# A change to a kernel

A Trainium2 kernel in raw Bass. Each change is traced through the code before it is run; then its result is given, and at the end why.

## The inputs

From the reference program:

~~~python
kernel_name = 'mk_flamingo_gated_d1_seqx_r4_d77ec5'
~~~

The reference program's inputs, by name, type and shape:

~~~text
x: float32 [4, 512, 512]
itok_BxS_13_99985: int32 [4, 512]
ctx_2048: float32 [4, 512, 512]
g_xattn: float32 [1]
g_ffn: float32 [1]
L0_ffn_w_gate: float32 [2048, 512]
L0_ffn_w_up: float32 [2048, 512]
L0_ffn_w_down: float32 [512, 2048]
~~~

## The kernel

This version passes the check below. Parts that the changes do not touch are left out, as marked.

~~~python
from contextlib import ExitStack
import concourse.bass as bass
from concourse import mybir
F32 = mybir.dt.float32
F32R = mybir.dt.float32r
BF16 = mybir.dt.bfloat16
I32 = mybir.dt.int32
I8 = mybir.dt.int8
ALU = mybir.AluOpType
ACT = mybir.ActivationFunctionType
AX_X = mybir.AxisListType.X
P = 128
T = 2048
D = 512
F = 2048
E = 4
NT = T // P
DC = D // P
FC = F // P
NQ = F // 512
VOCAB = 25000
PER_EXPERT = VOCAB // E
NI = NT + E - 1
N_LEAD = NT - 3
LAST_ORDER = (0, 2, 1, 3)
LN_EPS = 1e-5
Q_EPS = 1e-5
QB = 128.0
MAGIC = 12582912.0
HAD_SCALE = float(F) ** -0.5
C_ID, C_H, C_TRI, C_ONE, C_IOTA = 0, P, 2 * P, 3 * P, 4 * P
C_TOK, C_ROW = 5 * P, 5 * P + NT
C_PART, C_N = 5 * P + 2 * NT, 5 * P + 2 * NT + 4
def ds(i, n=1):
    return bass.ds(i, n)
class Steps:
    def __init__(self, eng, sem, base=0):
        self.eng, self.sem, self.base, self.n = eng, sem, base, 0
    def did(self, ins):
        ins.then_inc(self.sem, 1)
        self.n += 1
        return self.n
    def wait(self, number=None):
        self.eng.wait_ge(self.sem, self.base + (self.n if number is None else number))
def gated_moe_bitnet_kernel(nc, x, ids, ctxt, wgate, wup, wdown, gates, consts, out):
    with ExitStack() as persistent:
        def sb(name, shape, dt, stack=persistent):
            return stack.enter_context(nc.sbuf_tensor(name, shape, dt))
        def sem(name):
            return persistent.enter_context(nc.semaphore(name))
        cst = sb("cst", [P, C_N], F32)
        ident = cst[:, C_ID:C_ID + P]
        had = cst[:, C_H:C_H + P]
        xs = sb("xs", [P, NT, D], F32)
        wq = sb("wq", [P, 3, DC * F], BF16)
# ... lines 56 to 120 left out
        place_e = sb("place_e", [P, NT], F32, early)
        base_mask = sb("base_mask", [P, NT], F32, early)
        cut_mask = sb("cut_mask", [P, 3, 4], F32, early)
        weight = sb("weight", [P, NI], F32, early)
        tile_tab = sb("tile_tab", [P, NI], I32, early)
        exp_tab = sb("exp_tab", [P, NI], I32, early)
        early.close()
        late = ExitStack()
        xqT = sb("xqT", [P, 2, DC, P], BF16, late)
        sg = sb("sg", [P, 2, 512], F32, late)
        prod = sb("prod", [P, 2, FC, P], F32, late)
        bfly = sb("bfly", [P, FC, P], F32, late)
        mixed = sb("mixed", [P, 2, 3, FC // 2, P], F32, late)
        mT = sb("mT", [P, NQ, 4, P], F32, late)
        neg_had = sb("neg_had", [P, P], F32, late)
        y = sb("y", [P, 2, F], F32, late)
        yq = sb("yq", [P, 2, F], BF16, late)
        y8 = sb("y8", [P, 2, 512], I8, late)
        yqT = sb("yqT", [P, NQ, 4, P], BF16, late)
        ymax_part = sb("ymax_part", [P, 2, 4], F32, late)
        ymax = sb("ymax", [P, 2], F32, late)
        yamax = sb("yamax", [P, 2], F32, late)
        yrec = sb("yrec", [P, 2], F32, late)
        yqs = sb("yqs", [P, 2], F32, late)
        out_s = sb("out_s", [P, NT], F32, late)
        res = sb("res", [P, 2, D], F32, late)
        late.close()
        bank = [persistent.enter_context(nc.psum_tensor(f"bank{b}", [P, 512], F32)) for b in range(8)]
        ps_xT, ps_h, ps_aT, ps_y, ps_rank, ps_order, ps_wsum = (bank[b] for b in (0, 1, 2, 3, 4, 5, 6))
        ps_y_last = bank[4]
        ps_gate, ps_up, ps_mT, ps_had, ps_down = bank[0], (bank[1], bank[2]), (bank[3], bank[5]), bank[4], (bank[6], bank[7])
        end_had = (ps_had, ps_up[0])
        in_ids, in_small, in_gate = sem("in_ids"), sem("in_small"), sem("in_gate")
        in_slot = [sem(f"in_slot{c}") for c in range(4)]
        gathered = [sem(f"gathered{t}") for t in range(7)]
        dve_step, pool_step, act_step = sem("dve_step"), sem("pool_step"), sem("act_step")
        member_set, rank_done, picks_set, order_done, order_set = map(
            sem, ("member_set", "rank_done", "picks_set", "order_done", "order_set"))
        tables_set, tanh_done = sem("tables_set"), sem("tanh_done")
        ct_hi_set, ct_lo_set = sem("ct_hi_set"), sem("ct_lo_set")
        stats_set, rstd_set, xn_set = sem("stats_set"), sem("rstd_set"), sem("xn_set")
        xT_done, xT_hi_set, xT_lo_set = sem("xT_done"), sem("xT_hi_set"), sem("xT_lo_set")
        h_done, sil_set, act_set = sem("h_done"), sem("sil_set"), sem("act_set")
        aT_done, aT_hi_set, aT_lo_set = sem("aT_done"), sem("aT_hi_set"), sem("aT_lo_set")
        y_done, item_done = sem("y_done"), sem("item_done")
        wabs_set, wsum_done = sem("wabs_set"), sem("wsum_done")
        wclip_set, wq_set = sem("wclip_set"), sem("wq_set")
        fstats_set, frstd_set, xq_set = sem("fstats_set"), sem("frstd_set"), sem("xq_set")
        xamax_set, factors_set, xn2_set, xqs_set, xround_set = map(
            sem, ("xamax_set", "factors_set", "xn2_set", "xqs_set", "xround_set"))
        factor_c_set = sem("factor_c_set")
        pick_tile_set, row_picks_set = sem("pick_tile_set"), sem("row_picks_set")
        xrec_set, yamax_set, yrec_set = map(sem, ("xrec_set", "yamax_set", "yrec_set"))
        xqT_set = sem("xqT_set")
        gate_done, up_done, sg_set, prod_set = sem("gate_done"), sem("up_done"), sem("sg_set"), sem("prod_set")
        mixed_set, mT_done, mT_set = sem("mixed_set"), sem("mT_done"), sem("mT_set")
        had_done, y_set = sem("had_done"), sem("y_set")
        yqs_set, yround_set, yq_set, yq_end_set = map(
            sem, ("yqs_set", "yround_set", "yq_set", "yq_end_set"))
        down_done, res_set, sum_done = sem("down_done"), sem("res_set"), sem("sum_done")
        neg_had_set, yq_end_act = sem("neg_had_set"), sem("yq_end_act")
        yqT_set = [sem(f"yqT_set{m}") for m in range(NQ)]
        stored = [sem("stored0"), sem("stored1")]
        res_free = sem("res_free")
        block = persistent.enter_context(nc.Block())
        W_DRAM = (wgate, wup, wdown)
        @block.sync
        def _(sp):
            sp.dma_start(idt[:, :], ids).then_inc(in_ids, 16)
            sp.dma_start(cst[:, :], consts).then_inc(in_small, 16)
            sp.dma_start(gate_in[:, :], gates).then_inc(in_gate, 16)
            for e in range(E):
                sp.dma_start(stage[:, e, :], ctxt[:, e, :]).then_inc(in_slot[e], 16)
            for w in range(3):
                for c in range(4):
                    if w == 0:
                        sp.wait_ge(ct_lo_set, c + 1)
                    else:
                        sp.wait_ge(wq_set, 4 * (w - 1) + c + 1)
                    sp.dma_start(stage[:, c, :], W_DRAM[w][:, c, :]).then_inc(in_slot[c], 16)
            sp.wait_ge(wq_set, 9)
            def turn_x(t):
                sp.wait_ge(xq_set, t + 1)
                if t >= 2:
                    sp.wait_ge(up_done, NQ * (t - 1))
                sp.dma_start_transpose(xqT[:, t % 2, :, :], xq[:, t % 2, :]).then_inc(xqT_set, 16)
            def turn_y(t, m):
                if t == NT - 2:
                    sp.wait_ge((yq_end_set, yq_end_act)[m // 2], m % 2 + 1)
                elif t == NT - 1:
                    sp.wait_ge((yq_end_set, yq_end_act)[m % 2], 2 + m // 2 + 1)
                else:
                    sp.wait_ge(yq_set, t * NQ + (m + 1))
                if t >= 1:
                    sp.wait_ge(down_done, (t - 1) * NQ + (m + 1))
                sp.dma_start_transpose(yqT[:, m, :, :], yq[:, t % 2, 512 * m:512 * (m + 1)]).then_inc(yqT_set[m], 16)
            turn_x(0)
            for t in range(NT + 1):
                if t >= 4:
                    turn_y(t - 4, 3)
                if t >= 3:
                    turn_y(t - 3, 0)
                    turn_y(t - 3, 1)
                if t + 1 < NT:
                    turn_x(t + 1)
                if t >= 3:
                    turn_y(t - 3, 2)
            turn_y(NT - 3, 3)
            for t in (NT - 2, NT - 1):
                for m in range(NQ):
                    turn_y(t, m)
        @block.gpsimd
        def _(pool):
            nc.gpsimd.memset(neg_half[:, :], -0.5).then_inc(pool_step, 1)
            nc.gpsimd.nop().then_inc(res_free, 1)
            nc.gpsimd.nop().then_inc(res_free, 1)
            pool.wait_ge(order_set, 1)
            n = 1
            def gather(t):
                pool.indirect_dma_start(out=xs[:, t, :], out_offset=None, in_=x,
                                        in_offset=bass.IndirectOffsetOnAxis(ap=order[:, t:t + 1], axis=0),
                                        bounds_check=T - 1).then_inc(gathered[min(t, 6)], 16)
            def item_scale(k, n):
                b = k % 2
                pool.wait_ge(stats_set, k + 1)
                nc.gpsimd.tensor_scalar(item_var[:, b:b + 1], item_mv[:, b, 1:2], 1.0, LN_EPS, ALU.mult,
                                        ALU.add).then_inc(pool_step, 1)
                pool.wait_ge(pool_step, n + 1)
                nc.gpsimd.tensor_tensor(item_rstd[:, b:b + 1], item_var[:, b:b + 1], neg_half[:, :],
                                        ALU.pow).then_inc(rstd_set, 1)
                return n + 1
# ... lines 252 to 268 left out
            def ffn_scale(t, n):
                b = t % 2
                pool.wait_ge(fstats_set, t + 1)
                nc.gpsimd.tensor_scalar(ffn_var[:, b:b + 1], ffn_mv[:, b, 1:2], 1.0, LN_EPS, ALU.mult,
                                        ALU.add).then_inc(pool_step, 1)
                pool.wait_ge(pool_step, n + 1)
                nc.gpsimd.tensor_tensor(ffn_rstd[:, b:b + 1], ffn_var[:, b:b + 1], neg_half[:, :],
# ... lines 276 to 280 left out
            def x_int_scale(t):
                b = t % 2
                pool.wait_ge(xrec_set, t + 1)
                nc.gpsimd.tensor_scalar(xqs[:, b:b + 1], xrec[:, b:b + 1], QB, 1.0, ALU.mult,
                                        ALU.mult).then_inc(xqs_set, 1)
            def y_int_scale(t):
                b = t % 2
                pool.wait_ge(yamax_set, t + 1)
                nc.gpsimd.tensor_scalar(out_s[:, t:t + 1], yamax[:, b:b + 1], down_c[:, :], 1.0, ALU.mult, ALU.mult)
                pool.wait_ge(yrec_set, t + 1)
                nc.gpsimd.tensor_scalar(yqs[:, b:b + 1], yrec[:, b:b + 1], up_s[:, t:t + 1], QB, ALU.mult,
                                        ALU.mult).then_inc(yqs_set, 1)
            def ffn_factors(t):
                b = t % 2
                pool.wait_ge(xamax_set, t + 1)
                if t >= 2:
                    pool.wait_ge(sg_set, NQ * (t - 1))
                nc.gpsimd.tensor_scalar(gate_s[:, b:b + 1], xamax[:, b:b + 1], gate_c[:, :], 1.0, ALU.mult, ALU.mult)
                nc.gpsimd.tensor_scalar(up_s[:, t:t + 1], xamax[:, b:b + 1], up_c[:, :], 1.0, ALU.mult,
                                        ALU.mult).then_inc(factors_set, 1)
            def half_sum(t):
                b = t % 2
                pool.wait_ge(mixed_set, t + 1)
                pool.dma_start(mixed[:, b, 0, :, :], mixed[:, b, 2, :, :], accum_op=ALU.add).then_inc(sum_done, 16)
            n = ffn_scale(0, n)
            n = ffn_scale(1, n)
            pool.wait_ge(factor_c_set, 1)
            ffn_factors(0)
            for t in range(NT + 4):
# ... lines 310 to 314 left out
                if t >= 4:
                    r = t - 4
                    pool.wait_ge(res_set, r + 1)
                    pool.indirect_dma_start(out=out, in_=res[:, r % 2, :], in_offset=None,
                                            out_offset=bass.IndirectOffsetOnAxis(ap=order[:, r:r + 1], axis=0),
# ... lines 320 to 330 left out
        def _(pe):
            def f32_transposes(bank_, src, done):
                for c in range(4):
                    last = nc.tensor.transpose(bank_[:, c * P:(c + 1) * P], src(c), ident)
                last.then_inc(done, 1)
# ... lines 336 to 339 left out
            nc.tensor.matmul(ps_order[:, 64:128], cst[:, C_ONE:C_ONE + P], m, start=True,
                             stop=True).then_inc(rank_done, 1)
            pe.wait_ge(row_picks_set, 1)
            for half in range(2):
# ... lines 344 to 351 left out
            def spin(count):
                for _ in range(count):
                    nc.tensor.matmul(bank[7][:, :], spin_w, spin_x, start=True, stop=True)
            def expert_of(k):
                return pe.value_load(exp_tab[0:1, ds(k)], min_val=0, max_val=E - 1)
            def product(bank_, lhs_hi, lhs_lo, e, done):
                last = None
                for c in range(DC):
                    cols = slice(c * P, (c + 1) * P)
                    for n, (l, r) in enumerate(((lhs_hi, ct_hi), (lhs_hi, ct_lo), (lhs_lo, ct_hi))):
                        last = nc.tensor.matmul(bank_[:, :], l[:, cols], r[:, ds(e * DC + c), :],
                                                start=(c == 0 and n == 0), stop=(c == DC - 1 and n == 2))
                last.then_inc(done, 1)
            def x_transposes(k, b):
                pe.wait_ge(xn_set, k + 1)
                f32_transposes(ps_xT, lambda c: xn[:, b, c * P:(c + 1) * P], xT_done)
# ... lines 368 to 376 left out
            def a_transposes(k):
                pe.wait_ge(act_set, k + 1)
                f32_transposes(ps_aT, lambda c: act[:, c * P:(c + 1) * P], aT_done)
            def down_product(k, bank_=ps_y):
                e = expert_of(k)
                pe.wait_ge(aT_hi_set, k + 1)
                pe.wait_ge(aT_lo_set, k + 1)
                product(bank_, aT_hi[:, :], aT_lo[:, :], e, y_done)
# ... lines 385 to 394 left out
            def round_(w, last=False):
                for i in range(6):
                    k = w * 6 + (i + 1)
                    up_product(k, (i + 1) % 2)
                    if not (last and i == 5):
                        x_transposes(k + 1, i % 2)
                    down_product(k - 1)
                    a_transposes(k)
                    if i == 2:
                        pe.wait_ge(wabs_set, w * 4 + 4)
                        nc.tensor.matmul(ps_wsum[:, 0:4], cst[:, C_ONE:C_ONE + P],
                                         wabs[:, :], start=True, stop=True).then_inc(wsum_done, 1)
            with pe.Fori(0, 2) as w:
                round_(w)
# ... lines 409 to 427 left out
            def mix_transposes(t, b, n):
                if n == 0:
                    pe.wait_ge(mixed_set, t + 1)
                if n == 2:
                    pe.wait_ge(sum_done, t * 16 + 16)
                f32_transposes(ps_mT[n % 2], lambda c: mixed[:, b, 1 - n // 2, 4 * (n % 2) + c, :], mT_done)
            def hadamard(t, n, bank_):
                pe.wait_ge(mT_set, t * NQ + n + 1)
                for c in range(4):
                    last = nc.tensor.matmul(bank_[:, c * P:(c + 1) * P], mT[:, n % 2, c, :], had, start=True, stop=True)
                last.then_inc(had_done, 1)
            def down_product_int(t, b, m):
                pe.wait_ge(yqT_set[m], t * 16 + 16)
                for g in range(4):
                    block_ = (m + 2) % NQ * 4 + g
                    last = nc.tensor.matmul(ps_down[b][:, :], yqT[:, m, g, :], wq[:, 2, block_ * D:(block_ + 1) * D],
                                            start=(m == 0 and g == 0), stop=(m == 3 and g == 3))
                last.then_inc(down_done, 1)
            def body(t, b, gu=True, had_=True, down=True, down_last=True):
                for n in range(NQ):
                    y_quarter, t_down, b_down = (down, t - 3, 1 - b) if n == 3 else (down_last, t - 4, b)
                    m = (n - 3) % NQ
                    if had_:
                        mix_transposes(t - 2, b, n)
                    if gu:
                        if isinstance(t, int) and t == 0 and n == 1:
                            pe.wait_ge(aT_lo_set, NI)
                        gate_up(t, b, n)
                    if had_:
                        q = (t - 2) * NQ + n
                        if not (isinstance(q, int) and q == 0):
                            pe.wait_ge(y_set, q)
                        hadamard(t - 2, n, ps_had)
                    if y_quarter:
                        if m == 0 and not (isinstance(t, int) and t < 5):
                            pe.wait_ge(res_set, t - 4)
                        down_product_int(t_down, b_down, m)
            def last_transposes(p):
                if p == 0:
                    pe.wait_ge(mixed_set, NT)
                f32_transposes(ps_mT[p % 2], lambda c: mixed[:, (NT - 1) % 2, 2 * (p % 2), 4 * (p // 2) + c, :], mT_done)
            def last_hadamard(p):
                first = 2 * (p // 2)
                upper, lower = (first + 2) % NQ, (first + 3) % NQ
                pe.wait_ge(mT_set, (NT - 1) * NQ + first + 2)
                if p == 0:
                    pe.wait_ge(neg_had_set, 1)
                for c in range(4):
                    nc.tensor.matmul(end_had[p % 2][:, c * P:(c + 1) * P], mT[:, upper, c, :], had, start=True, stop=False)
                    last = nc.tensor.matmul(end_had[p % 2][:, c * P:(c + 1) * P], mT[:, lower, c, :],
                                            had if p % 2 else neg_had[:, :], start=False, stop=True)
                last.then_inc(had_done, 1)
            def drain():
                Z, A, B, C = NT - 4, NT - 3, NT - 2, NT - 1
                def mix(n):
                    if n >= 2:
                        pe.wait_ge(mT_set, B * NQ + n - 1)
                    mix_transposes(B, B % 2, n)
                def had_b(n):
                    pe.wait_ge(y_set, B * NQ + n - 1)
                    hadamard(B, n, end_had[n % 2])
                mix(0)
                mix(1)
                down_product_int(Z, Z % 2, 1)
                had_b(0)
                down_product_int(Z, Z % 2, 2)
                had_b(1)
                mix(2)
                mix(3)
                down_product_int(Z, Z % 2, 3)
                had_b(2)
                had_b(3)
                for p in range(2):
                    pe.wait_ge(mT_set, B * NQ + p + 3)
                    last_transposes(p)
                pe.wait_ge(res_set, A - 1)
                down_product_int(A, A % 2, 0)
                pe.wait_ge(y_set, B * NQ + 3)
                last_hadamard(0)
                for p in range(2, 4):
                    last_transposes(p)
                down_product_int(A, A % 2, 1)
                pe.wait_ge(y_set, B * NQ + 4)
                last_hadamard(1)
                down_product_int(A, A % 2, 2)
                for p in range(2, 4):
                    pe.wait_ge(y_set, C * NQ + p - 1)
                    last_hadamard(p)
                down_product_int(A, A % 2, 3)
                for t in (B, C):
                    pe.wait_ge(res_set, t - 1)
                    for m in range(NQ):
                        down_product_int(t, t % 2, m)
            pe.wait_ge(wq_set, 8)
            for t in range(4):
                if t == 3:
                    pe.wait_ge(wq_set, 12)
                body(t, t % 2, had_=t >= 2, down=t >= 3, down_last=False)
                if t == 0:
                    down_product(NI - 1, ps_y_last)
            with pe.Fori(2, NT // 2 - 1) as pair:
                for b in range(2):
                    t = pair * 2
                    body(t + b, b)
            for t in range(NT - 2, NT):
                body(t, t % 2)
            drain()
        @block.scalar
        def _(act_e):
# ... lines 537 to 539 left out
            for e in range(E):
                act_e.wait_ge(in_slot[e], 16)
                nc.scalar.activation(ct_hi[:, e * DC:(e + 1) * DC, :].rearrange("p c n -> p (c n)"), stage[:, e, :],
                                     ACT.Copy).then_inc(ct_hi_set, 1)
                if e == 0:
                    act_e.wait_ge(pick_tile_set, 1)
                    act_e.wait_ge(in_small, 16)
                    nc.scalar.activation(pick_part[:, :, 1, :], pick_tile[:, :, :], ACT.Copy,
                                         scale=cst[:, C_PART:C_PART + 1]).then_inc(row_picks_set, 1)
            def x_upper(k, b):
                act_e.wait_ge(xT_done, k + 1)
                nc.scalar.activation(xT_hi[:, :], ps_xT[:, :], ACT.Copy).then_inc(xT_hi_set, 1)
            def silu_h(k):
                act_e.wait_ge(h_done, k + 1)
                nc.scalar.activation(sil, ps_h[:, :], ACT.Silu).then_inc(sil_set, 1)
            def a_upper(k):
                act_e.wait_ge(aT_done, k + 1)
                nc.scalar.activation(aT_hi[:, :], ps_aT[:, :], ACT.Copy).then_inc(aT_hi_set, 1)
            def weight_abs(w, c):
                act_e.wait_ge(in_slot[c], w * 16 + 32)
                nc.scalar.activation(wq[:, 2, c * F:(c + 1) * F], stage[:, c, :], ACT.Abs,
                                     accum_out=wabs[:, c:c + 1]).then_inc(wabs_set, 1)
            def weight_round(w, c):
                act_e.wait_ge(wclip_set, w * 4 + (c + 1))
                act_e.wait_ge(ct_hi_set, E)
                nc.scalar.activation(wq[:, ds(w), c * F:(c + 1) * F].rearrange("p a n -> p (a n)"),
                                     stage[:, c, :], ACT.Copy, bias=-MAGIC).then_inc(wq_set, 1)
            x_upper(0, 0)
            silu_h(0)
            x_upper(1, 1)
            a_upper(0)
            def ln_normalise(t, b):
                act_e.wait_ge(frstd_set, t + 1)
                act_e.wait_ge(ct_hi_set, E)
                nc.scalar.activation(xn2[:, b, :], xs[:, ds(t), :].rearrange("p a n -> p (a n)"), ACT.Identity,
                                     scale=ffn_rstd[:, b:b + 1], bias=ffn_shift[:, b:b + 1]).then_inc(xn2_set, 1)
            def ln_round(t, b):
                act_e.wait_ge(xqs_set, t + 1)
                nc.scalar.activation(xn2[:, b, :], xn2[:, b, :], ACT.Copy, bias=MAGIC,
                                     scale=xqs[:, b:b + 1]).then_inc(xround_set, 1)
# ... lines 580 to 602 left out
            def y_round(t, b, m):
                q = t * NQ + m
                if not (isinstance(q, int) and q < 2):
                    act_e.wait_ge(yq_set, q - 1)
                nc.scalar.activation(y8[:, m % 2, :], y[:, b, 512 * m:512 * (m + 1)], ACT.Copy,
                                     scale=yqs[:, b:b + 1]).then_inc(yround_set, 1)
            def y_widen(t, b, m):
                act_e.wait_ge(yround_set, t * NQ + m + 1)
                nc.scalar.activation(yq[:, b, 512 * m:512 * (m + 1)], y8[:, m % 2, :], ACT.Copy).then_inc(yq_set, 1)
            def mT_evacuate(t, n):
                q = t * NQ + n
                act_e.wait_ge(mT_done, q + 1)
                if not (isinstance(q, int) and q < 2):
                    act_e.wait_ge(had_done, q - 1)
                nc.scalar.activation(mT[:, n % 2, :, :].rearrange("p c m -> p (c m)"), ps_mT[n % 2][:, :],
                                     ACT.Copy).then_inc(mT_set, 1)
            def y_evacuate(t, b, n, bank_):
                act_e.wait_ge(had_done, t * NQ + n + 1)
                nc.scalar.activation(y[:, b, 512 * n:512 * (n + 1)], bank_[:, :], ACT.Copy).then_inc(y_set, 1)
            def body(t, b, gu=True, had_=True, rnd=True, rnd_last=True, xt=True):
                for n in range(NQ):
                    rounding, t_rnd, b_rnd = (rnd, t - 3, 1 - b) if n >= 1 else (rnd_last, t - 4, b)
                    m = (n - 1) % NQ
                    if had_:
                        mT_evacuate(t - 2, n)
                    if rounding and n != 1:
                        y_round(t_rnd, b_rnd, m)
                    if gu:
                        q = t * NQ + n
                        act_e.wait_ge(gate_done, q + 1)
                        if not (isinstance(q, int) and q < 2):
                            act_e.wait_ge(prod_set, q - 1)
                        if n == 0:
                            act_e.wait_ge(factors_set, t + 1)
                        nc.scalar.activation(sg[:, n % 2, :], ps_gate[:, :], ACT.Silu,
                                             scale=gate_s[:, b:b + 1]).then_inc(sg_set, 1)
                    if rounding and n == 1:
                        act_e.wait_ge(yqs_set, t_rnd + 1)
                        y_round(t_rnd, b_rnd, m)
                    if rounding:
                        y_widen(t_rnd, b_rnd, m)
                    if xt and n == 0:
                        ln_normalise(t + 1, 1 - b)
                    if xt and n == 2:
                        ln_round(t + 1, 1 - b)
                    if had_:
                        y_evacuate(t - 2, b, n, ps_had)
            def last_evacuate(p):
                act_e.wait_ge(mT_done, (NT - 1) * NQ + p + 1)
                act_e.wait_ge(had_done, (NT - 1) * NQ - 2 if p < 2 else (NT - 1) * NQ)
                nc.scalar.activation(mT[:, (p + 2) % NQ, :, :].rearrange("p c m -> p (c m)"), ps_mT[p % 2][:, :],
                                     ACT.Copy).then_inc(mT_set, 1)
            def end_integers(t, m, i):
                b = t % 2
                if i % 2 == 0:
                    act_e.wait_ge(yqs_set, t + 1)
                if i < 2:
                    act_e.wait_ge(yq_set, (NT - 2) * NQ)
                else:
                    act_e.wait_ge(yq_end_act, i - 1)
                nc.scalar.activation(y8[:, i % 2, :], y[:, b, 512 * m:512 * (m + 1)], ACT.Copy,
                                     scale=yqs[:, b:b + 1]).then_inc(yround_set, 1)
                act_e.wait_ge(yround_set, (NT - 2) * NQ + i + 1)
                act_e.wait_ge(yqT_set[m], t * 16 - 16)
                nc.scalar.activation(yq[:, b, 512 * m:512 * (m + 1)], y8[:, i % 2, :],
                                     ACT.Copy).then_inc(yq_end_act, 1)
            def drain():
                Z, A, B, C = NT - 4, NT - 3, NT - 2, NT - 1
                def integers(t, m):
                    y_round(t, t % 2, m)
                    y_widen(t, t % 2, m)
                mT_evacuate(B, 0)
                mT_evacuate(B, 1)
                integers(Z, 3)
                y_evacuate(B, B % 2, 0, end_had[0])
                y_evacuate(B, B % 2, 1, end_had[1])
                act_e.wait_ge(yqs_set, A + 1)
                integers(A, 0)
                mT_evacuate(B, 2)
                mT_evacuate(B, 3)
                integers(A, 1)
                y_evacuate(B, B % 2, 2, end_had[0])
                y_evacuate(B, B % 2, 3, end_had[1])
                last_evacuate(0)
                last_evacuate(1)
                integers(A, 2)
                integers(A, 3)
                last_evacuate(2)
                last_evacuate(3)
                last_y(0)
                last_y(1)
                end_integers(B, 2, 0)
                end_integers(B, 3, 1)
                last_y(2)
                last_y(3)
                end_integers(C, 1, 2)
                end_integers(C, 3, 3)
            def last_y(p):
                n = LAST_ORDER[p]
                act_e.wait_ge(had_done, (NT - 1) * NQ + p + 1)
                nc.scalar.activation(y[:, (NT - 1) % 2, 512 * n:512 * (n + 1)], end_had[p % 2][:, :],
                                     ACT.Copy).then_inc(y_set, 1)
            for t in range(4):
                body(t, t % 2, had_=t >= 2, rnd=t >= 3, rnd_last=False)
                if t == 0:
                    weight_round(2, 3)
            with act_e.Fori(2, NT // 2 - 1) as pair:
                for b in range(2):
                    t = pair * 2
                    body(t + b, b)
            for t in range(NT - 2, NT):
                body(t, t % 2, xt=t < NT - 1)
                if t == NT - 2:
                    nc.scalar.activation(neg_had[:, :], had, ACT.Copy, scale=-1.0).then_inc(neg_had_set, 1)
            drain()
        @block.vector
        def _(dve):
            tt, ts, stt = nc.vector.tensor_tensor, nc.vector.tensor_scalar, nc.vector.scalar_tensor_tensor
            st = Steps(dve, dve_step)
            dve.wait_ge(in_ids, 16)
            for e in range(1, E):
                st.did(ts(member[:, e, :], idt[:, :], float(PER_EXPERT * e), None, ALU.is_ge))
            st.did(nc.vector.memset(incl[:, :], 1.0))
            st.wait()
            st.did(ts(member[:, 0, :], member[:, 1, :], -1.0, 1.0, ALU.mult, ALU.add))
            for e in range(1, E - 1):
                last = tt(member[:, e, :], member[:, e, :], member[:, e + 1, :], ALU.subtract)
            last.then_inc(member_set, 1)
            def ct_lower(e):
                dve.wait_ge(ct_hi_set, e + 1)
                hi = ct_hi[:, e * DC:(e + 1) * DC, :].rearrange("p c n -> p (c n)")
                lo = ct_lo[:, e * DC:(e + 1) * DC, :].rearrange("p c n -> p (c n)")
                tt(lo, stage[:, e, :], hi.bitcast(F32), ALU.subtract).then_inc(ct_lo_set, 1)
            dve.wait_ge(in_small, 16)
            st.did(nc.vector.tensor_copy(iota_bf[:, :], cst[:, C_IOTA:C_IOTA + P]))
            dve.wait_ge(rank_done, 1)
            st.did(nc.vector.tensor_copy(total[:, :], ps_order[:, 64:128]))
            st.wait()
            st.did(nc.vector.tensor_tensor_scan(excl[:, :], incl[:, :], total[:, :], 0.0, ALU.mult, ALU.add))
            st.wait()
            st.did(tt(excl[:, :], excl[:, :], total[:, :], ALU.subtract))
# ... lines 744 to 761 left out
            def row_picks(half):
                own = slice(NT // 2 * half, NT // 2 * (half + 1))
                tt(pick_row[:, own, :], iota_bf[:, :].unsqueeze(1).to_broadcast([P, NT // 2, P]),
                   lo_f[:, own].unsqueeze(2).to_broadcast([P, NT // 2, P]), ALU.is_equal).then_inc(picks_set, 1)
# ... lines 766 to 773 left out
            stt(order[:, :], order_part[:, 0, :], float(P), order_part[:, 1, :], ALU.mult,
                ALU.add).then_inc(order_set, 1)
            row0 = cst[:, C_ROW:C_ROW + NT]
            places = cst[:, C_TOK:C_TOK + NT]
# ... lines 778 to 808 left out
            L, X = N_LEAD, N_LEAD + E - 1
# ... lines 810 to 820 left out
            def tile_of(k):
                if isinstance(k, int) and k < N_LEAD:
                    return k
                return dve.value_load(tile_tab[0:1, ds(k)], min_val=0, max_val=NT - 1)
            def rows(tau):
                return xs[:, ds(tau), :].rearrange("p a n -> p (a n)")
            def stats(k, b, s, tau=None):
                tau = tile_of(k) if tau is None else tau
                s.did(nc.vector.bn_stats(item_stats[:, b, :], rows(tau)))
                s.wait()
                nc.vector.memset(spacer[:, :], 0.0)
                nc.vector.bn_aggr(item_mv[:, b, :], item_stats[:, b, :]).then_inc(stats_set, 1)
            def normalise(k, b, tau=None):
                tau = tile_of(k) if tau is None else tau
                dve.wait_ge(rstd_set, k + 1)
                dve.wait_ge(stats_set, k + 1)
                ts(xn[:, b, :], rows(tau), item_mv[:, b, 0:1], item_rstd[:, b:b + 1], ALU.subtract,
                   ALU.mult).then_inc(xn_set, 1)
            def x_lower(k, b):
                dve.wait_ge(xT_hi_set, k + 1)
                tt(xT_lo[:, :], ps_xT[:, :], xT_hi[:, :].bitcast(F32), ALU.subtract).then_inc(xT_lo_set, 1)
            def act_mul(k):
                dve.wait_ge(sil_set, k + 1)
                tt(act, ps_h[:, :], sil, ALU.mult).then_inc(act_set, 1)
            def a_lower(k):
                dve.wait_ge(aT_hi_set, k + 1)
                tt(aT_lo[:, :], ps_aT[:, :], aT_hi[:, :].bitcast(F32), ALU.subtract).then_inc(aT_lo_set, 1)
            def update(k, bank_=ps_y, tau=None):
                tau = tile_of(k) if tau is None else tau
                dve.wait_ge(y_done, k + 1)
                stt(rows(tau), bank_[:, :], weight[:, ds(k)], rows(tau), ALU.mult, ALU.add).then_inc(item_done, 1)
            ct_lower(0)
            dve.wait_ge(gathered[0], 16)
# ... lines 854 to 868 left out
            def ln_stats(t, b, s):
                s.did(nc.vector.bn_stats(ffn_stats[:, b, :], rows(t)))
            def ln_aggregate(t, b, s):
                s.wait()
                nc.vector.memset(spacer[:, :], 0.0)
                nc.vector.bn_aggr(ffn_mv[:, b, :], ffn_stats[:, b, :]).then_inc(fstats_set, 1)
            def ln_max(t, b, s):
                dve.wait_ge(xn2_set, t + 1)
                return s.did(nc.vector.tensor_reduce(xmax[:, b:b + 1], xn2[:, b, :], AX_X, ALU.max,
                                                     apply_absolute_value=True))
            def ln_clip(b, s, max_step):
                s.wait(max_step)
                ts(xamax[:, b:b + 1], xmax[:, b:b + 1], Q_EPS, None, ALU.max).then_inc(xamax_set, 1)
            def ln_reciprocal(t, b):
                dve.wait_ge(xamax_set, t + 1)
                nc.vector.reciprocal(xrec[:, b:b + 1], xamax[:, b:b + 1]).then_inc(xrec_set, 1)
            def ln_quantise(t, b):
                dve.wait_ge(xround_set, t + 1)
                if not (isinstance(t, int) and t < 2):
                    dve.wait_ge(xqT_set, t * 16 - 16)
                ts(xq[:, b, :], xn2[:, b, :], MAGIC, QB - 1, ALU.subtract, ALU.min).then_inc(xq_set, 1)
            def round_(w, s, last=False):
                for i in range(6):
# ... lines 892 to 926 left out
                    if last and i == 4:
                        step = ln_max(0, 0, s)
                        ln_clip(0, s, step)
                        ln_reciprocal(0, 0)
                        dve.wait_ge(xrec_set, 1)
# ... lines 932 to 934 left out
                    if i == 2:
                        dve.wait_ge(wsum_done, w + 1)
                        s.did(nc.vector.tensor_reduce(wsum[:, ds(w)], ps_wsum[:, 0:4], AX_X, ALU.add))
                        s.wait()
                        s.did(ts(wmean[:, ds(w)], wsum[:, ds(w)], 1.0 / (D * F), Q_EPS, ALU.mult, ALU.max))
                        s.wait()
                        s.did(nc.vector.reciprocal(wscale[:, ds(w)], wmean[:, ds(w)]))
                        s.wait()
                    if i >= 2:
                        s.did(ts(stage[:, c, :], stage[:, c, :], wscale[:, ds(w)], 1.0, ALU.mult, ALU.min))
                        s.wait()
                        ts(stage[:, c, :], stage[:, c, :], -1.0, MAGIC, ALU.max, ALU.add).then_inc(wclip_set, 1)
                dve.wait_ge(item_done, w * 6 + 6)
            for w in range(3):
                round_(w, st, last=w == 2)
            dve.wait_ge(wq_set, 11)
            def y_max(t, b, part, quarters, s):
                first, end = quarters
                dve.wait_ge(y_set, t * NQ + end)
                return s.did(nc.vector.tensor_reduce(ymax_part[:, b, part:part + 1], y[:, b, 512 * first:512 * end],
                                                     AX_X, ALU.max, apply_absolute_value=True))
            def y_max_all(b, s, part_step, parts=2):
                s.wait(part_step)
                return s.did(nc.vector.tensor_reduce(ymax[:, b:b + 1], ymax_part[:, b, 0:parts], AX_X, ALU.max))
            def y_clip(t, b, s, max_step):
                dve.wait_ge(factors_set, t + 1)
                s.wait(max_step)
                ts(yamax[:, b:b + 1], ymax[:, b:b + 1], up_s[:, ds(t)], Q_EPS, ALU.mult, ALU.max).then_inc(yamax_set, 1)
            def y_reciprocal(t, b):
                dve.wait_ge(yamax_set, t + 1)
                nc.vector.reciprocal(yrec[:, b:b + 1], yamax[:, b:b + 1]).then_inc(yrec_set, 1)
            def multiply(t, b, n):
                dve.wait_ge(sg_set, t * NQ + (n + 1))
                dve.wait_ge(up_done, t * NQ + (n + 1))
                tt(prod[:, b, 4 * n:4 * n + 4, :].rearrange("p c m -> p (c m)"), ps_up[n % 2][:, :],
                   sg[:, n % 2, :], ALU.mult).then_inc(prod_set, 1)
            def butterfly(b, n, half):
                if n == 3:
                    return tt(mixed[:, b, 1, :, :], mixed[:, b, 0, :, :], mixed[:, b, 2, :, :], ALU.subtract)
                src = (prod[:, b, :, :], bfly[:, :, :], prod[:, b, :, :])[n]
                src = src.rearrange("p (g two h) m -> p g two (h m)", two=2, h=2 ** n)
                if n == 2:
                    dst = mixed[:, b, 0:3:2, :, :].rearrange("p g (two h) m -> p g two (h m)", two=2)
                else:
                    dst = (bfly[:, :, :], prod[:, b, :, :])[n]
                    dst = dst.rearrange("p (g two h) m -> p g two (h m)", two=2, h=2 ** n)
                return tt(dst[:, :, half], src[:, :, 0], src[:, :, 1], ALU.subtract if half else ALU.add)
            def finish(t, b):
                dve.wait_ge(down_done, t * NQ + NQ)
                dve.wait_ge(res_free, t + 1)
                stt(res[:, b, :], ps_down[b][:, :], out_s[:, ds(t)], rows(t), ALU.mult, ALU.add).then_inc(res_set, 1)
            def body(t, b, s, gu=True, bf=True, ym=True, rnd=True, fin=True, ln=True, ln2=True):
                o = 1 - b
                for n in range(NQ):
                    if ln and n == 2:
                        ln_reciprocal(t + 1, o)
                    if ln and n == 3:
                        ln_quantise(t + 1, o)
                    if rnd and n == 0 and gu:
                        y_step = y_max(t - 3, o, 1, (2, 4), s)
                    if bf:
                        if n == 0:
                            dve.wait_ge(prod_set, (t - 1) * NQ + NQ)
                        else:
                            s.wait(bfly_step)
                        if n == 2 and not (isinstance(t, int) and t < 3):
                            dve.wait_ge(mT_done, (t - 3) * NQ + NQ)
                        if n < 3:
                            s.did(butterfly(o, n, 0))
                    if rnd and n == 0 and not gu:
                        y_step = y_max(t - 3, o, 1, (2, 4), s)
                    if rnd and n == 1:
                        y_reciprocal(t - 3, o)
                    if fin and n == 3:
                        finish(t - 4, b)
                    if bf:
                        if n == 3:
                            butterfly(o, n, 1).then_inc(mixed_set, 1)
                        else:
                            bfly_step = s.did(butterfly(o, n, 1))
                    if rnd and n == 0:
                        y_step = y_max_all(o, s, y_step)
                    if ln and n == 1:
                        max_step = ln_max(t + 1, o, s)
                    if ln2 and n == 3:
                        ln_stats(t + 2, b, s)
                    if ym and n == 2:
                        y_max(t - 2, b, 0, (0, 2), s)
                    if gu:
                        late = isinstance(t, int) and t == 1
                        if late and n == 1:
                            update(NI - 1, ps_y_last)
                            multiply(t, b, 0)
                        if not (late and n == 0):
                            multiply(t, b, n)
                    if ln and n == 1:
                        ln_clip(o, s, max_step)
                    if ln2 and n == 3:
                        ln_aggregate(t + 2, b, s)
                    if rnd and n == 0:
                        y_clip(t - 3, o, s, y_step)
            def y_integers(t, b, m):
                quarter = y[:, b, 512 * m:512 * (m + 1)]
                st.did(ts(quarter, quarter, yqs[:, b:b + 1], MAGIC, ALU.mult, ALU.add))
                st.wait()
                dve.wait_ge(yqT_set[m], t * 16 - 16)
                ts(yq[:, b, 512 * m:512 * (m + 1)], quarter, MAGIC, QB - 1, ALU.subtract,
                   ALU.min).then_inc(yq_end_set, 1)
            def end_scales(t, step, parts):
                b = t % 2
                step = y_max_all(b, st, step, parts)
                y_clip(t, b, st, step)
                y_reciprocal(t, b)
                dve.wait_ge(yrec_set, t + 1)
                ts(yqs[:, b:b + 1], yrec[:, b:b + 1], up_s[:, t:t + 1], QB, ALU.mult, ALU.mult).then_inc(yqs_set, 1)
                st.did(ts(out_s[:, t:t + 1], yamax[:, b:b + 1], down_c[:, :], None, ALU.mult))
            def drain():
                Z, A, B, C = NT - 4, NT - 3, NT - 2, NT - 1
                c = C % 2
                dve.wait_ge(prod_set, C * NQ + NQ)
                st.did(butterfly(c, 0, 0))
                step = y_max(A, A % 2, 1, (2, 4), st)
                level = st.did(butterfly(c, 0, 1))
                end_scales(A, step, 2)
                for n in (1, 2):
                    st.wait(level)
                    if n == 2:
                        dve.wait_ge(mT_done, A * NQ + NQ)
                    st.did(butterfly(c, n, 0))
                    last = butterfly(c, n, 1)
                    if n == 1:
                        level = st.did(last)
                    else:
                        last.then_inc(mixed_set, 1)
                y_max(B, B % 2, 0, (0, 2), st)
                step = y_max(B, B % 2, 1, (2, 4), st)
                end_scales(B, step, 2)
                dve.wait_ge(yqs_set, B + 1)
                for m in range(2):
                    y_integers(B, B % 2, m)
                finish(Z, Z % 2)
                for p in range(NQ):
                    if p == 2:
                        finish(A, A % 2)
                    dve.wait_ge(y_set, C * NQ + p + 1)
                    n = LAST_ORDER[p]
                    step = st.did(nc.vector.tensor_reduce(ymax_part[:, c, p:p + 1], y[:, c, 512 * n:512 * (n + 1)],
                                                          AX_X, ALU.max, apply_absolute_value=True))
                end_scales(C, step, NQ)
                dve.wait_ge(yqs_set, C + 1)
                for m in (0, 2):
                    y_integers(C, c, m)
                finish(B, B % 2)
                finish(C, c)
            def flags(t):
                return dict(gu=t < NT, bf=1 <= t <= NT, ym=2 <= t < NT, rnd=3 <= t, fin=4 <= t,
                            ln=t < NT - 1, ln2=t < NT - 2)
            for t in range(4):
                before = st.n
                if t == 1:
                    dve.wait_ge(wq_set, 12)
                body(t, t % 2, st, **flags(t))
                if t == 1:
                    dve.wait_ge(item_done, NI)
            base, per = st.n, st.n - before
            with dve.Fori(2, NT // 2 - 1) as pair:
                for b in range(2):
                    t = pair * 2
                    s = Steps(dve, dve_step, (t + (b - 4)) * per + base)
# ... lines 1104 to 1124 left out
def kernel(x, itok_BxS_13_99985, ctx_2048, g_xattn, g_ffn, L0_ffn_w_gate, L0_ffn_w_up, L0_ffn_w_down):
# ... lines 1126 to 1128 left out
    def rows_in_chunks(a, parts):
        return a.reshape(parts, P, -1).transpose(1, 0, 2)
# ... lines 1131 to 1133 left out
    arrays = {
# ... lines 1135 to 1140 left out
        "gates_dram": np.tile(np.concatenate([np.asarray(g_xattn), np.asarray(g_ffn)]), (P, 1)),
# ... lines 1142 to 1145 left out
    aps = [nc.dram_tensor(n, a.shape, mybir.dt.from_np(a.dtype), kind="ExternalInput").ap()
           for n, a in arrays.items()]
    out = nc.dram_tensor("out_dram", (T, D), F32, kind="ExternalOutput").ap()
# ... lines 1149 to 1152 left out
~~~

## The check

Each version is built for the chip and then run in the instruction-level simulator with its race detector on. The run must end, and the outputs must be finite and agree with the reference within bounds. A version can fail by a data race, a semaphore race, a deadlock, NaN or inf, wrong values, a read of memory that it has not written, or a refusal by the build. The simulator fills memory that was never written with NaN and refuses most reads of bytes that still belong to an earlier tile. The race detector takes semaphore waits and drains, with what follows from them, as order. Queue order serves between TensorE's matmuls and transposes, except in the row-tile case below; on another engine it does not order a compute instruction's write after an earlier compute instruction's read, whatever the distance. It also counts as data races, when nothing orders them, two engines on one PSUM bank and 32-partition quadrant, reads included; two matmuls from different row tiles of one tiling mode into one bank and quadrant; and two Pool instructions in which different Q7 cores both read or both write the same 16 partitions, the cores being counted from each operand's start partition. A wait on an engine's compute instruction covers its earlier compute instructions. Most reads of SBUF or PSUM bytes last written under another tensor's name are refused, padding included.

## Change 1, to the kernel above

~~~diff
--- before.py
+++ after.py
@@ -133,6 +133,8 @@
         mixed = sb("mixed", [P, 2, 3, FC // 2, P], F32, late)
         mT = sb("mT", [P, NQ, 4, P], F32, late)
         neg_had = sb("neg_had", [P, P], F32, late)
+        ident_bf = sb("ident_bf", [P, P], BF16, late)
+        yT_end = sb("yT_end", [P, NQ, 4, P], BF16, late)
         y = sb("y", [P, 2, F], F32, late)
         yq = sb("yq", [P, 2, F], BF16, late)
         y8 = sb("y8", [P, 2, 512], I8, late)
@@ -150,6 +152,7 @@
         ps_y_last = bank[4]
         ps_gate, ps_up, ps_mT, ps_had, ps_down = bank[0], (bank[1], bank[2]), (bank[3], bank[5]), bank[4], (bank[6], bank[7])
         end_had = (ps_had, ps_up[0])
+        ps_down_last, ps_yT = bank[0], (bank[2], bank[5], bank[3], bank[4])
         in_ids, in_small, in_gate = sem("in_ids"), sem("in_small"), sem("in_gate")
         in_slot = [sem(f"in_slot{c}") for c in range(4)]
         gathered = [sem(f"gathered{t}") for t in range(7)]
@@ -179,6 +182,8 @@
             sem, ("yqs_set", "yround_set", "yq_set", "yq_end_set"))
         down_done, res_set, sum_done = sem("down_done"), sem("res_set"), sem("sum_done")
         neg_had_set, yq_end_act = sem("neg_had_set"), sem("yq_end_act")
+        yT_done, yT_dve_set, yT_act_set = sem("yT_done"), sem("yT_dve_set"), sem("yT_act_set")
+        last_max_set = sem("last_max_set")
         yqT_set = [sem(f"yqT_set{m}") for m in range(NQ)]
         stored = [sem("stored0"), sem("stored1")]
         res_free = sem("res_free")
@@ -207,8 +212,6 @@
             def turn_y(t, m):
                 if t == NT - 2:
                     sp.wait_ge((yq_end_set, yq_end_act)[m // 2], m % 2 + 1)
-                elif t == NT - 1:
-                    sp.wait_ge((yq_end_set, yq_end_act)[m % 2], 2 + m // 2 + 1)
                 else:
                     sp.wait_ge(yq_set, t * NQ + (m + 1))
                 if t >= 1:
@@ -226,9 +229,8 @@
                 if t >= 3:
                     turn_y(t - 3, 2)
             turn_y(NT - 3, 3)
-            for t in (NT - 2, NT - 1):
-                for m in range(NQ):
-                    turn_y(t, m)
+            for m in range(NQ):
+                turn_y(NT - 2, m)
         @block.gpsimd
         def _(pool):
             nc.gpsimd.memset(neg_half[:, :], -0.5).then_inc(pool_step, 1)
@@ -506,18 +508,38 @@
                 last_hadamard(0)
                 for p in range(2, 4):
                     last_transposes(p)
-                down_product_int(A, A % 2, 1)
                 pe.wait_ge(y_set, B * NQ + 4)
                 last_hadamard(1)
-                down_product_int(A, A % 2, 2)
                 for p in range(2, 4):
                     pe.wait_ge(y_set, C * NQ + p - 1)
+                    pe.wait_ge(last_max_set, p - 1)
                     last_hadamard(p)
-                down_product_int(A, A % 2, 3)
-                for t in (B, C):
-                    pe.wait_ge(res_set, t - 1)
-                    for m in range(NQ):
-                        down_product_int(t, t % 2, m)
+                for m in range(1, NQ):
+                    down_product_int(A, A % 2, m)
+                pe.wait_ge(res_set, B - 1)
+                down_product_int(B, B % 2, 0)
+                down_product_int(B, B % 2, 1)
+                y_transposes(0)
+                y_transposes(1)
+                down_product_int(B, B % 2, 2)
+                y_transposes(2)
+                down_product_int(B, B % 2, 3)
+                y_transposes(3)
+                for m in range(NQ):
+                    pe.wait_ge((yT_dve_set, yT_act_set)[m % 2], m // 2 + 1)
+                    for g in range(4):
+                        block_ = (m + 2) % NQ * 4 + g
+                        last = nc.tensor.matmul(ps_down_last[:, :], yT_end[:, m, g, :],
+                                                wq[:, 2, block_ * D:(block_ + 1) * D],
+                                                start=(m == 0 and g == 0), stop=(m == 3 and g == 3))
+                last.then_inc(down_done, NQ)
+            def y_transposes(m):
+                pe.wait_ge((yq_end_set, yq_end_act)[m % 2], 2 + m // 2 + 1)
+                for g in range(4):
+                    cols = slice(512 * m + g * P, 512 * m + (g + 1) * P)
+                    last = nc.tensor.matmul(ps_yT[m][:, g * P:(g + 1) * P], yq[:, (NT - 1) % 2, cols], ident_bf[:, :],
+                                            start=True, stop=True)
+                last.then_inc(yT_done, 1)
             pe.wait_ge(wq_set, 8)
             for t in range(4):
                 if t == 3:
@@ -692,11 +714,15 @@
                 last_y(0)
                 last_y(1)
                 end_integers(B, 2, 0)
+                last_y(2)
                 end_integers(B, 3, 1)
-                last_y(2)
                 last_y(3)
                 end_integers(C, 1, 2)
                 end_integers(C, 3, 3)
+                for m in (1, 3):
+                    act_e.wait_ge(yT_done, m + 1)
+                    nc.scalar.activation(yT_end[:, m, :, :].rearrange("p g t -> p (g t)"), ps_yT[m][:, :],
+                                         ACT.Copy).then_inc(yT_act_set, 1)
             def last_y(p):
                 n = LAST_ORDER[p]
                 act_e.wait_ge(had_done, (NT - 1) * NQ + p + 1)
@@ -713,6 +739,7 @@
             for t in range(NT - 2, NT):
                 body(t, t % 2, xt=t < NT - 1)
                 if t == NT - 2:
+                    nc.scalar.activation(ident_bf[:, :], ident, ACT.Copy)
                     nc.scalar.activation(neg_had[:, :], had, ACT.Copy, scale=-1.0).then_inc(neg_had_set, 1)
             drain()
         @block.vector
@@ -954,7 +981,8 @@
                 return s.did(nc.vector.tensor_reduce(ymax_part[:, b, part:part + 1], y[:, b, 512 * first:512 * end],
                                                      AX_X, ALU.max, apply_absolute_value=True))
             def y_max_all(b, s, part_step, parts=2):
-                s.wait(part_step)
+                if part_step is not None:
+                    s.wait(part_step)
                 return s.did(nc.vector.tensor_reduce(ymax[:, b:b + 1], ymax_part[:, b, 0:parts], AX_X, ALU.max))
             def y_clip(t, b, s, max_step):
                 dve.wait_ge(factors_set, t + 1)
@@ -979,10 +1007,10 @@
                     dst = (bfly[:, :, :], prod[:, b, :, :])[n]
                     dst = dst.rearrange("p (g two h) m -> p g two (h m)", two=2, h=2 ** n)
                 return tt(dst[:, :, half], src[:, :, 0], src[:, :, 1], ALU.subtract if half else ALU.add)
-            def finish(t, b):
+            def finish(t, b, bank_=None):
                 dve.wait_ge(down_done, t * NQ + NQ)
                 dve.wait_ge(res_free, t + 1)
-                stt(res[:, b, :], ps_down[b][:, :], out_s[:, ds(t)], rows(t), ALU.mult, ALU.add).then_inc(res_set, 1)
+                stt(res[:, b, :], (ps_down[b] if bank_ is None else bank_)[:, :], out_s[:, ds(t)], rows(t), ALU.mult, ALU.add).then_inc(res_set, 1)
             def body(t, b, s, gu=True, bf=True, ym=True, rnd=True, fin=True, ln=True, ln2=True):
                 o = 1 - b
                 for n in range(NQ):
@@ -1074,18 +1102,22 @@
                     y_integers(B, B % 2, m)
                 finish(Z, Z % 2)
                 for p in range(NQ):
-                    if p == 2:
-                        finish(A, A % 2)
-                    dve.wait_ge(y_set, C * NQ + p + 1)
-                    n = LAST_ORDER[p]
-                    step = st.did(nc.vector.tensor_reduce(ymax_part[:, c, p:p + 1], y[:, c, 512 * n:512 * (n + 1)],
-                                                          AX_X, ALU.max, apply_absolute_value=True))
-                end_scales(C, step, NQ)
+                    dve.wait_ge(had_done, C * NQ + p + 1)
+                    nc.vector.tensor_reduce(ymax_part[:, c, p:p + 1], end_had[p % 2][:, :],
+                                            AX_X, ALU.max, apply_absolute_value=True).then_inc(last_max_set, 1)
+                dve.wait_ge(last_max_set, NQ)
+                end_scales(C, None, NQ)
                 dve.wait_ge(yqs_set, C + 1)
+                dve.wait_ge(y_set, C * NQ + NQ)
                 for m in (0, 2):
                     y_integers(C, c, m)
+                finish(A, A % 2)
+                for m in (0, 2):
+                    dve.wait_ge(yT_done, m + 1)
+                    nc.vector.tensor_copy(yT_end[:, m, :, :].rearrange("p g t -> p (g t)"),
+                                          ps_yT[m][:, :]).then_inc(yT_dve_set, 1)
                 finish(B, B % 2)
-                finish(C, c)
+                finish(C, c, ps_down_last)
             def flags(t):
                 return dict(gu=t < NT, bf=1 <= t <= NT, ym=2 <= t < NT, rnd=3 <= t, fin=4 <= t,
                             ln=t < NT - 1, ln2=t < NT - 2)
~~~

### Trace

1. Hunks in order.
   - Late SBUF gains `ident_bf` (256 B per partition) and `yT_end` (4096 B).
   - New PSUM aliases: `ps_down_last` = bank 0, `ps_yT` = banks 2, 5, 3, 4.
   - New semaphores: `yT_done`, `yT_dve_set`, `yT_act_set`, `last_max_set`.
   - `turn_y` loses its tile NT-1 branch, and the sync loop its last four DMA transposes.
   - PE drain: A's down products 1 and 2 move after the hadamards, where product 3 already stood; `last_hadamard(p)` for p = 2, 3 also waits `last_max_set`; tile C is transposed by matmul against `ident_bf`, and its down product goes to bank 0 with one `then_inc(down_done, NQ)`.
   - ACT drain: `last_y(2)` moves before `end_integers(B, 3, 1)`; two evacuations of `ps_yT[1]` and `ps_yT[3]` are added.
   - ACT writes `ident_bf` just before `neg_had`.
   - `y_max_all` accepts `None`; `finish` takes a bank.
   - DVE drain: the four last maxima read `end_had[p % 2]` in PSUM, waiting `had_done` in place of `y_set`; `finish(A)` moves after C's integers; banks 2 and 3 are copied to `yT_end`.

2. Space and placement. Growth is 4352 B per partition. Lines 56 to 120 are left out, so neither the total nor the early/late overlap can be formed. No verdict rests on that.

3. `ident_bf`: is it written before PE reads it? ACT writes it under that name, then `neg_had` with `then_inc(neg_had_set, 1)`. PE's `last_hadamard(0)` runs `pe.wait_ge(neg_had_set, 1)`, which covers the earlier ACT instruction, and `y_transposes` comes later on PE. Ordered. Both matmul operands, `yq` and `ident_bf`, are BF16, and the fp32 output is 4 × 128 columns, one 2 KiB bank.

4. Numbers for the drain: NT = 16, so Z = 12, A = 13, B = 14, C = 15, with C*NQ = 60. `end_had` is (bank 4, bank 1).
   - p = 0: PE `last_hadamard(0)` writes bank 4 and raises `had_done` to 61.
   - p = 1: bank 1, `had_done` 62.
   - p = 2: bank 4, 63, after `y_set` 61 and `last_max_set` 1.
   - p = 3: bank 1, 64, after `y_set` 62 and `last_max_set` 2.
   So PE overwrites neither bank before both readers are done. PE against each reader closes.

5. Do the two readers have an order between themselves? ACT's `last_y(0)` runs `act_e.wait_ge(had_done, (NT - 1) * NQ + p + 1)`, which is 61, then `nc.scalar.activation(y[...], end_had[p % 2][:, :], ACT.Copy)`: it reads all of bank 4. DVE at p = 0 runs `dve.wait_ge(had_done, C * NQ + p + 1)`, also 61, then `nc.vector.tensor_reduce(ymax_part[:, c, p:p + 1], end_had[p % 2][:, :], ...)`: all of bank 4, all four quadrants. The same increment releases both.

6. An order through another semaphore is possible in principle. For ACT after DVE: `last_max_set` is waited only by PE for p >= 2 and by DVE itself; ACT has no wait on it. Before `last_y(0)`, ACT's waits are on `mT_done`, `had_done`, `yqs_set` for A, and the integer chain; none follows DVE's p = 0 reduction. For DVE after ACT: DVE's earlier drain waits include `mixed`-side counts, `y_set` for A and B, `yqT_set[m]` at 208 (thirteen transposes, tiles 0..12), Z's `down_done` and `res_free`; none of its drain waits up to the p = 0 reduction needs `last_y(0)`. The old `dve.wait_ge(y_set, C * NQ + p + 1)`, which did put ACT's evacuation first, was removed; its replacement `dve.wait_ge(y_set, C * NQ + NQ)` stands only after all four reductions and `end_scales`.

7. The same holds for every p. At p = 2, PE's wait on `y_set` 61 and `last_max_set` 1 orders the readers of p = 0 before p = 2, but the readers of p = 2 are again both released by `had_done` 63. At p = 1 and p = 3 the shared bank is 1. ACT has `end_integers(B, 2, 0)` between `last_y(1)` and `last_y(2)`, which may separate them in time but makes no ordering edge.

8. Both accesses are reads, but the Trainium skill's "PSUM — Partial Sum Buffer" page says the collision covers any two of the three engines on one bank and quadrant, a ScalarE read beside a VectorE read included, and that the hardware does not arbitrate. The check counts reads too. Pair found: ACT copy and DVE reduction on bank 4, unordered.

9. Does a deadlock stop the run earlier? PE's hadamards for p = 2, 3 need `y_set` 61 and 62 from `last_y(0)` and `last_y(1)`, which need only `had_done` 61 and 62. `last_y(2)` follows `end_integers(B, 2, 0)`, which needs `yqs_set` B + 1, issued by DVE before its p loop, and Z's `yqT_set`. `turn_y(B, m)` needs A's `down_done`, which PE issues after the hadamards; A's products need A's transposes, already fed by `integers(A, ...)`. B's products need `res_set` 13, and `finish(Z)` is the thirteenth. No cycle appears.

10. Remaining places. `y_transposes(3)` reuses bank 4: it follows `yq_end_act` 4 on ACT, and PE's earlier `y_transposes(2)` waited `yq_end_set` 4, which is after DVE's reductions. Banks 3 and 5 were evacuated before `mT_set` reached the value `last_hadamard(2)` waits. `ps_down_last` in bank 0 was last read by ACT's `sg` activation, far earlier. Each `yT_end` quarter is written under its own name, then waited on through `yT_dve_set` or `yT_act_set` before PE reads it. `finish(C)` waits `down_done` 64, which 60 + 4 reaches. An increment of 4 on a compute instruction is unusual, since the skill's quick reference gives 1 for compute; whether the build refuses it is not shown.

11. Weighing: the ACT/DVE pair on banks 4 and 1 has no ordering edge on any schedule and is met at p = 0, before the new transposes and bank 0 product. The increment of 4 and the unseen SBUF total are only possibilities. The forecast is that the race detector reports a PSUM bank conflict between `last_y` and the new maximum over `end_had`.

Verdict before the run: it fails with a data race (chance of passing: 4 in 100).

### Result

The version failed with a data race.

~~~text
PsumBankConflict: PSUM bank conflict (core 0): Activation READ(bank4) and the earlier DVE READ(bank4) both use PSUM bank 4, partitions 0-31, and nothing orders them: the earlier instruction is DVE instruction #630 and engine Activation is only synchronized with DVE instructions through #617.
Prior Instruction I-5640 : DVE TensorReduce wait:S[had_done]>=61 out=[dt.float32@ymax_part_set+4:[[8, 128], [1, 1]]] in=[dt.float32@bank4_set:[[512, 128], [1, 512]]] op=AluOpType.max axis=AxisListType.X apply_absolute_value=True  update:S[last_max_set]++1
Current Instruction I-4412 : ACT Activation wait:S[had_done]>=61 out=[dt.float32@y_set+2048:[[4096, 128], [1, 512]]] in=[dt.float32@bank4_set:[[512, 128], [1, 512]], 0, 1, 0] func=ActivationFunctionType.Copy  update:S[y_set]++1
~~~

## Trying a fix

Steps 5 to 7 found it: DVE #630 is the p = 0 maximum, the ACT copy `last_y(0)`; both wait `had_done` 61 and read bank 4, ACT knowing DVE only through #617. A wait on `last_max_set` in `last_y` orders all four pairs and keeps the maximum first.

~~~diff
--- before.py
+++ after.py
@@ -727,4 +727,5 @@
                 n = LAST_ORDER[p]
                 act_e.wait_ge(had_done, (NT - 1) * NQ + p + 1)
+                act_e.wait_ge(last_max_set, p + 1)
                 nc.scalar.activation(y[:, (NT - 1) % 2, 512 * n:512 * (n + 1)], end_had[p % 2][:, :],
                                      ACT.Copy).then_inc(y_set, 1)
~~~

Each ACT copy now follows the DVE maximum of its p. No cycle appears: maxima 0 and 1 need no `last_y`, and maxima 2 and 3 need only copies 0 and 1, through PE. C's integers on ACT still see their quarters, because `yround_set` 58 and 59 cover `last_y(2)` and `last_y(3)`. The increment of 4 on `down_done` and the shifted late tensors, whose early neighbours are left out, remain the risks; a pass is likely. Chance of passing: 85 in 100.

The patched version passed the check.

The pass confirms that one wait in `last_y` removes the race and deadlocks nothing; the patched version was not run on a chip. The order is needed: copy and maximum share a bank. It gives up their overlap, since each ACT copy now waits for its maximum; the move to PSUM and the new transposes stay. PE's `pe.wait_ge(last_max_set, p - 1)` is now implied by its `y_set` wait.

## Why change 1 failed

The check's rule decides: two engines on one PSUM bank and 32-partition quadrant need an order, reads included. Before the change, the maxima reduced `y` in SBUF, so ACT alone read these banks in that phase.

The Trainium skill's PSUM page reports that such a pair of reads raises `PSUM_COLLISION` and mostly returns wrong data. A run on a chip in which the two reads overlap would therefore be harmed; none was made.

The trace in hindsight. The forecast before the first run was right. Steps 5 and 6 decided it.

Step 9 is false for one quarter: "A's `down_done`, which PE issues after the hadamards". `down_product_int(A, A % 2, 0)` stands before `last_hadamard(0)`; only quarters 1 to 3 come after the last hadamard. The conclusion that no cycle appears is unaffected.

Step 2 and the doubt about `then_inc(down_done, NQ)` rested on unseen facts. The failing version was built and simulated, and the patched version keeps that increment, `ident_bf` and `yT_end`, so none of them stopped the check. That settles nothing about the chip.

To carry over. When an access is moved to a PSUM bank and quadrant that another engine also uses, even if both only read, look for an order between the two, direct or through a third engine; a shared wait on the producing matmul orders neither after the other.
